# A change to a kernel

A Trainium2 kernel in raw Bass. Each change is traced through the code before it is run; then its result is given, and at the end why.

## The inputs

The reference program's inputs, by name, type and shape:

~~~text
x: float32 [2, 256, 256]
ctx_768: float32 [2, 4096, 192]
mask_BxS_bf1: bool [2, 256]
mask_BxS2_bf1: bool [2, 4096]
L0_xattn_Wq: float32 [256, 256]
L0_xattn_bq: float32 [256]
L0_xattn_Wk: float32 [192, 256]
L0_xattn_bk: float32 [256]
L0_xattn_Wv: float32 [192, 256]
L0_xattn_bv: float32 [256]
L0_xattn_Wo: float32 [256, 256]
L0_xattn_bo: float32 [256]
L0_attn_Uq: float32 [8, 32, 32]
L0_attn_Vq: float32 [8, 32, 32]
L0_attn_bq: float32 [8, 32]
L0_attn_Uk: float32 [8, 32, 32]
L0_attn_Vk: float32 [8, 32, 32]
L0_attn_bk: float32 [8, 32]
L0_attn_Uv: float32 [8, 32, 32]
L0_attn_Vv: float32 [8, 32, 32]
L0_attn_bv: float32 [8, 32]
L0_ffn_gate_w: float32 [16, 256]
L0_ffn_w1: float32 [16, 256, 128]
L0_ffn_w3: float32 [16, 256, 128]
L0_ffn_w2: float32 [16, 128, 256]
L1_xattn_Wq: float32 [256, 128]
L1_xattn_Wk: float32 [192, 128]
L1_xattn_Wv: float32 [192, 256]
L1_xattn_W_film_in: float32 [256, 512]
L1_xattn_b_film_in: float32 [512]
L1_xattn_W_film_out: float32 [256, 512]
L1_xattn_b_film_out: float32 [512]
L1_xattn_g_norm_in: float32 [256]
L1_xattn_b_norm_in: float32 [256]
L1_xattn_g_norm_out: float32 [256]
L1_xattn_b_norm_out: float32 [256]
L1_xattn_g_ffn: float32 [256]
L1_xattn_b_ffn: float32 [256]
L1_xattn_W1: float32 [256, 1024]
L1_xattn_b1: float32 [1024]
L1_xattn_W2: float32 [1024, 256]
L1_xattn_b2: float32 [256]
L1_xattn_log_dt: float32 [256]
L1_xattn_A_re: float32 [256, 64]
L1_xattn_A_im: float32 [256, 64]
L1_xattn_C_re: float32 [256, 64]
L1_xattn_C_im: float32 [256, 64]
L1_xattn_D_skip: float32 [256]
L1_xattn_mod_gate: float32 []
L1_attn_W_Q: float32 [8, 256, 32]
L1_attn_W_K: float32 [8, 256, 32]
L1_attn_W_V: float32 [8, 256, 32]
L1_attn_W_G: float32 [256, 256]
L1_attn_W_O: float32 [256, 256]
L1_attn_gn_weight: float32 [256]
L1_attn_gn_bias: float32 [256]
L1_ffn_W: float32 [32, 256, 256]
L1_ffn_b: float32 [32, 256]
L1_ffn_ids: int32 [8]
L1_ffn_weights: float32 [8]
~~~

## The kernel

This version passes the check below. Parts that the changes do not touch are left out, as marked.

~~~python
import math
import numpy as np
import concourse.bass as bass
from concourse import mybir
F32 = mybir.dt.float32
BF16 = mybir.dt.bfloat16
F32R = mybir.dt.float32r
I32 = mybir.dt.int32
U8 = mybir.dt.uint8
BYTES = {F32: 4, F32R: 4, BF16: 2, I32: 4, U8: 1}
ALU = mybir.AluOpType
ACT = mybir.ActivationFunctionType
AX = mybir.AxisListType
P = 128
D = 256
DC = 192
DCM = DC - P
NB = 2
S = 256
T = NB * S
NT = T // P
S2 = 4096
H0, D0 = 16, 16
BLK = 512
# ... lines 25 to 33 left out
EPS = 1e-5
class Flag:
    def __init__(self, sem, base):
        self.sem, self.base, self.n = sem, base, 0
    def up(self, ins, by=1):
        self.n += by
        return ins.then_inc(self.sem, by)
    def at(self, n):
        return self.sem, self.base + n
class Steps:
    def __init__(self, eng, own):
        self.eng, self.own, self.last = eng, own, None
    def do(self, ins, flag=None):
        flag = flag or self.own
        flag.up(ins)
        self.last = flag
    def wait(self):
        if self.last:
            self.eng.wait_ge(*self.last.at(self.last.n))
    def then(self, ins, flag=None):
        self.do(ins, flag)
        self.wait()
# ... lines 56 to 71 left out
def build(nc, ins, out):
    pe, act, dve, pool, sp = nc.tensor, nc.scalar, nc.vector, nc.gpsimd, nc.sync
# ... lines 74 to 76 left out
    def sb(name, shape, dt=F32):
        size = -(-math.prod(shape[1:]) * BYTES[dt] // 32) * 32
        spot[0] += size
        assert spot[0] <= END, (name, spot[0] - END)
        return nc.alloc_sbuf_tensor_at(name, shape, dt, offset=spot[0] - size)
    def phase_begins(at=None):
        marks.append(spot[0])
        spot[0] = spot[0] if at is None else at
        flags.append([])
    def phase_ends():
        nc.all_engine_barrier()
        spot[0] = marks.pop()
        idle.extend((f.sem, f.base + f.n) for f in flags.pop())
    def flag(name):
        f = Flag(*idle.pop(0)) if idle else Flag(nc.alloc_semaphore(name), 0)
        flags[-1].append(f)
        return f
    def run(*programs):
        with nc.allow_non_contiguous_dma(reason="short vectors and small transposed weights"):
            for program in programs:
                program()
    def row(name):
        return ins[name].rearrange("(a n) -> a n", a=1)
# ... lines 100 to 102 left out
    bank = nc.alloc_psum_tensor("bank", [P, 8, 512], F32)
    ident = sb("ident", [P, P])
# ... lines 105 to 108 left out
    xn = sb("xn", [P, NT, D])
    xT = sb("xT", [P, 2, T])
# ... lines 111 to 115 left out
    ln_var, ln_root, ln_made = flag("ln_var"), flag("ln_root"), flag("ln_made")
    turned, xT_made = flag("turned"), flag("xT_made")
    proj_made, x_added = flag("proj_made"), flag("x_added")
    vec = Steps(dve, flag("vec"))
# ... lines 120 to 129 left out
        ident_made.up(pool.affine_select(out=ident[:, :], in_=ident[:, :], compare_op=ALU.not_equal, fill=1.0,
                                         base=0, pattern=[[-1, P]], channel_multiplier=1))
    run(start_sync, start_pool, start_vector)
    def norm_stats(src):
        for i in range(NT):
            vec.do(dve.bn_stats(stats[:, i, :], src[:, i, :]))
        vec.wait()
        for i in range(NT):
            vec.do(dve.bn_aggr(mv[:, i, :], stats[:, i, :]))
        vec.wait()
# ... lines 140 to 146 left out
    def norm_vector(dst, src):
        norm_stats(src)
        norm_apply(dst, src)
    def norm_scalar(k):
        act.wait_ge(*ln_var.at(k + 1))
        ln_root.up(act.sqrt(rstd[:, :], rstd[:, :]))
    def turn_tensor(src, banks=(0, 1)):
        for kt in range(2):
            for i in range(NT):
                t = pe.transpose(bank[:, banks[kt], i * P:(i + 1) * P], src(i, kt), ident[:, :])
            turned.up(t)
    def turn_scalar(k, banks=(0, 1)):
        for kt in range(2):
            act.wait_ge(*turned.at(2 * k + kt + 1))
            xT_made.up(act.copy(xT[:, kt, :], bank[:, banks[kt], :]))
    def project_tensor(srcT, w, bias, first_bank):
        for i in range(NT):
            for kt in range(2):
                t = pe.matmul(bank[:, first_bank + i, 0:D], srcT[:, kt, i * P:(i + 1) * P], w[:, kt, :],
                              start=(kt == 0), stop=(kt == 1 and bias is None))
            if bias is not None:
                t = pe.matmul(bank[:, first_bank + i, 0:D], ones[0:1, 0:P], bias, start=False, stop=True)
            proj_made.up(t)
    def add_vector(k, first_bank):
        for i in range(NT):
            dve.wait_ge(*proj_made.at(NT * k + i + 1))
            vec.do(dve.tensor_tensor(x[:, i, :], bank[:, first_bank + i, 0:D], x[:, i, :], ALU.add), x_added)
    def tokens_of(a):
        return lambda i, kt: a[:, i, kt * P:(kt + 1) * P]
# ... lines 176 to 214 left out
        for dst, src in zip(wch, (are, aim)):
# ... lines 216 to 234 left out
        for k, dst in enumerate(s4_dst):
# ... lines 236 to 274 left out
    def keys_sync():
# ... lines 276 to 283 left out
        for name, at, n in WEIGHTS:
# ... lines 285 to 288 left out
        for n in range(NBLK):
# ... lines 290 to 292 left out
            cols = slice(blk * BLK, (blk + 1) * BLK)
# ... lines 294 to 418 left out
    def keys_tensor():
# ... lines 420 to 428 left out
        def turn_tokens(kt):
            if kt == 0:
                pe.wait_ge(*ln_made.at(4))
            else:
                pe.wait_ge(*xT_made.at(1))
# ... lines 434 to 436 left out
        def queries(mt):
            pe.wait_ge(*wq_in.at(32))
            pe.wait_ge(*xT_made.at(2))
# ... lines 440 to 479 left out
    G = 8
# ... lines 481 to 582 left out
    def heads_sync():
# ... lines 584 to 589 left out
        def load_keys(p, q):
            if p >= 2:
                sp.wait_ge(*st_made.at(UNITS * (p - 2) + 8 * (q + 1)))
            cols = slice(q * 1024, (q + 1) * 1024)
# ... lines 594 to 611 left out
    def heads_tensor():
        def max_step(p, u):
            at, c, qt = place[p, u], u // 2, u % 2
# ... lines 615 to 643 left out
        def scores(p, j):
            at = UNITS * p + 2 * j
            if j == 0:
                pe.wait_ge(*max_read.at(place[p, "rows"] + 1))
            if at >= 2:
                pe.wait_ge(*p_made.at(at - 1))
            for c in range(2):
                k0 = (2 * j + c) * P
                for a in range(2):
                    rows = slice(HALF_P * a, HALF_P * a + NROW)
                    t = pe.matmul(bank[:, 4 + (at + a) % 3, c * S:(c + 1) * S], ks[p % 2][rows, k0:k0 + P],
                                  qs[p % 3][rows, :], start=True, stop=True)
                    if c:
                        st_made.up(t)
        def weigh(p, g, a):
            at = UNITS * p + 4 * g
            b, h = p // (H0 // 2), 2 * p % H0 + a
            pe.wait_ge(*p_made.at(at + 3 + a))
            if g == 0 and a == 0 and p:
                pe.wait_ge(*oT_copied.at(p))
            for c in range(4):
                t = pe.matmul(bank[32 * c:32 * c + VW, 7, a * S:(a + 1) * S], V[:, b * NCH + 4 * g + c, h, :],
                              pT[:, (at + 2 * (c // 2) + a) % 8, c % 2 * S:(c % 2 + 1) * S],
                              start=(g == 0 and a == 0), stop=(g == G - 1 and a == 1))
            pv_made.up(t)
# ... lines 669 to 675 left out
        for at in range(place[1, LEAD - 1] + 1):
            pass_on(*passing[at])
        for p in range(NP_):
            for j in range(16):
# ... lines 680 to 684 left out
                if j % 2 and (p or j > 1):
                    last = G * p + j // 2 - 1
# ... lines 687 to 693 left out
        pe.wait_ge(*xT_made.at(4))
# ... lines 695 to 720 left out
    def heads_vector():
        def max_step(p, u):
            at, c, qt = place[p, u], u // 2, u % 2
# ... lines 724 to 726 left out
            if u == 15:
                dve.wait_ge(*max_read.at(at + 1))
                nmax_made.up(dve.tensor_reduce(nmax[:, :, :].rearrange("p t (a m) -> p a t m", a=2)[:, :, :, MAX_ROW],
                                               rmax[p % 2][:, :, :, :], AX.X, ALU.max, negate=True))
        def copy_rows(p):
            at = place[p, "rows"]
            dve.wait_ge(*max_made.at(at + 1))
            for a in range(2):
                r = HALF_P * a + MAX_ROW
                t = dve.tensor_copy(qs[p % 3][r:r + 1, :], bank[r:r + 1, 2 * (at % 2), 0:S])
            max_read.up(t)
        def divide(p):
# ... lines 739 to 743 left out
            den_made.up(dve.reciprocal(rden[:, :, :], o[:, :, :, D0]))
            dve.wait_ge(*den_made.at(p + 1))
            for a in range(2):
                for qt in range(2):
                    t = dve.tensor_scalar(ao[:, p, a, qt, :], o[:, a, qt, 0:D0], rden[:, a, qt:qt + 1], None, ALU.mult)
# ... lines 749 to 751 left out
        for q in range(4):
            fold_made.up(dve.tensor_copy(fold[32 * q:32 * q + 32, :], ident[0:32, 0:VW]))
# ... lines 754 to 762 left out
        for i in range(NT):
            b, qt = i // 2, i % 2
            aoc_made.up(dve.tensor_copy(aoc[:, i, :].rearrange("p (h a d) -> p h a d", h=H0 // 2, a=2),
                                        ao[:, b * H0 // 2:(b + 1) * H0 // 2, :, qt, :]))
        add_vector(0, 2)
    run(heads_sync, powers_pool, heads_vector, heads_scalar, heads_tensor)
    phase_ends()
    phase_ends()
    HA, DA = 8, 32
    phase_begins()
# ... lines 773 to 779 left out
    sA = sb("sA", [P, HA, S])
# ... lines 781 to 788 left out
    def low_sync():
        sp.wait_ge(*low_zeroed.at(6))
        low_in.up(sp.dma_start(lowbv[:, :], ins["L0_attn_bv"].rearrange("h d -> (h d)").rearrange("(a n) -> a n", a=1)), 16)
        for k, c in enumerate("qkv"):
            for h in range(HA):
                r = slice((h % 4) * DA, (h % 4 + 1) * DA)
                low_in.up(sp.dma_start(lowV[c][r, h // 4, r], ins["L0_attn_V" + c][h, :, :].rearrange("r d -> d r")), 16)
                low_in.up(sp.dma_start(lowU[c][r, h // 4, r], ins["L0_attn_U" + c][h, :, :].rearrange("d r -> r d")), 16)
            for m in range(2):
                low_in.up(sp.dma_start(lowb[:, k, m:m + 1],
                                       ins["L0_attn_b" + c][4 * m:4 * m + 4, :].rearrange("h (d a) -> (h d) a", a=1)), 16)
# ... lines 800 to 804 left out
    def low_tensor():
        def score_tile(i):
            for h in range(HA):
                r = slice((h % 4) * DA, (h % 4 + 1) * DA)
                t = pe.matmul(bank[:, h % 4, (h // 4) * S:(h // 4 + 1) * S], qk["q"][r, h // 4, i * P:(i + 1) * P],
                              qk["k"][r, h // 4, i // 2 * S:(i // 2 + 1) * S], start=True, stop=True)
            sA_scored.up(t)
        pe.wait_ge(*ln_made.at(4 * 2))
        turn_tensor(tokens_of(xn))
        pe.wait_ge(*low_in.at(16 * (1 + 3 * (2 * HA + 2))))
        pe.wait_ge(*xT_made.at(6))
        for k, c in enumerate("qkv"):
            for m in range(2):
                low_mid.up(pe.matmul(bank[:, 2 + m, :], lowV[c][:, m, :], xT[:, m, :], start=True, stop=True))
# ... lines 819 to 833 left out
        for i in range(NT):
# ... lines 835 to 838 left out
            for h in range(HA):
                for k in range(2):
                    t = pe.transpose(bank[:, 4 + h // 2, (h % 2) * S + k * P:(h % 2) * S + (k + 1) * P],
                                     sA[:, h, k * P:(k + 1) * P], ident[:, :])
# ... lines 843 to 851 left out
    def low_scalar():
        def exps(i):
# ... lines 854 to 856 left out
            for h in range(HA):
                sA_made.up(act.activation(sA[:, h, :], bank[:, h % 4, (h // 4) * S:(h // 4 + 1) * S], ACT.Exp,
                                          bias=mA[:, h:h + 1]))
        norm_scalar(1)
        turn_scalar(2)
        for k in range(3):
            for m in range(2):
                act.wait_ge(*low_mid.at(2 * k + m + 1))
                lowT_made.up(act.copy(lowT[:, m, :], bank[:, 2 + m, :]))
        act.wait_ge(*lowv_made.at(1))
        act.wait_ge(*vA_one.at(1))
        for i in range(NT):
            b, h = 6 + i // 2, (i % 2) * D
            vA_made.up(act.copy(vA[:, i, :, 0:DA], bank[:, b, h:h + D].rearrange("p (h d) -> p h d", h=HA)))
        for i in range(NT):
            exps(i)
    def low_vector():
        norm_vector(xn, x)
        dve.wait_ge(*low_in.at(16 * (1 + 3 * (2 * HA + 2))))
        for k, c in enumerate("qk"):
# ... lines 877 to 880 left out
        def maxima(i):
# ... lines 882 to 884 left out
            mA_made.up(dve.tensor_reduce(mA[:, :], bank[:, 0:4, :].rearrange("p c (a k) -> p a c k", a=2), AX.X, ALU.max,
                                         negate=True))
        maxima(0)
        for i in range(NT):
# ... lines 889 to 895 left out
            vec.then(dve.reciprocal(rA[:, :], o[:, :, DA]))
# ... lines 897 to 900 left out
        vec.wait()
    run(low_pool, low_sync, low_vector, low_scalar, low_tensor)
    phase_ends()
    NE, FI, TOP, PAD = 16, 128, 4, 4
    phase_begins()
# ... lines 906 to 919 left out
        flag(n) for n in ("gate_in", "gw_turned", "gwT_made", "lg_made", "nm_made", "prob_made", "gu_made", "gate_done",
                          "hid_done", "y_made", "y_added"))
    def moe_sync():
        gate_in.up(sp.dma_start(gwr[:, :], ins["L0_ffn_gate_w"]), 16)
        for e in range(NE):
            if e >= 4:
                sp.wait_ge(*y_made.at(e - 3))
            for k, w in enumerate((ins["L0_ffn_w1"], ins["L0_ffn_w3"])):
                w_in[e % 4].up(sp.dma_start(w13[e % 4][:, k, :, :], w[e].rearrange("(k p) i -> p k i", p=P)), 16)
            w_in[e % 4].up(sp.dma_start(w2e[e % 4][:, :], ins["L0_ffn_w2"][e]), 16)
    def moe_tensor():
        pe.wait_ge(*ln_made.at(4 * 3))
        turn_tensor(tokens_of(xn))
        pe.wait_ge(*gate_in.at(16))
        for kt in range(2):
            t = pe.transpose(bank[:, 2, kt * NE:(kt + 1) * NE], gwr[:, kt * P:(kt + 1) * P], ident[0:NE, 0:NE])
        gw_turned.up(t)
        pe.wait_ge(*gwT_made.at(1))
        pe.wait_ge(*xT_made.at(8))
        for i in range(NT):
            for kt in range(2):
                t = pe.matmul(bank[:, 3, i * NE:(i + 1) * NE], xT[:, kt, i * P:(i + 1) * P], gwT[:, kt, :],
                              start=(kt == 0), stop=(kt == 1))
        lg_made.up(t)
        def up(e):
            j = e % 2
            pe.wait_ge(*w_in[e % 4].at(48 * (e // 4 + 1)))
            if e >= 2:
                pe.wait_ge(*hid_done.at(e - 1))
            for k in range(2):
                for kt in range(2):
                    t = pe.matmul(bank[:, 2 * j + k, :], w13[e % 4][:, k, kt, :], xT[:, kt, :], start=(kt == 0), stop=(kt == 1))
            gu_made.up(t)
# ... lines 953 to 967 left out
    def moe_scalar():
        norm_scalar(2)
        turn_scalar(3)
# ... lines 971 to 978 left out
    def moe_vector():
        norm_vector(xn, x)
# ... lines 981 to 984 left out
        nm_made.up(dve.tensor_reduce(nm[:, :], lg[:, :, :], AX.X, ALU.max, negate=True))
# ... lines 986 to 988 left out
        vec.then(dve.reciprocal(den[:, :], den[:, :]))
        for i in range(NT):
            vec.do(dve.tensor_scalar(prob[:, i, 0:NE], prob[:, i, 0:NE], den[:, i:i + 1], None, ALU.mult))
        vec.wait()
        for i in range(NT):
            vec.do(dve.max(best[:, i, :], prob[:, i, :]))
        vec.wait()
        for k in range(PAD):
            vec.do(dve.memset(best[:, :, TOP + k:TOP + k + 1], -1.0 - k))
        vec.wait()
        for i in range(NT):
            vec.do(dve.match_replace(rest[:, i, :], best[:, i, :], prob[:, i, :], 0.0))
        vec.then(dve.tensor_reduce(den[:, :], best[:, :, 0:TOP], AX.X, ALU.add))
        vec.do(dve.reciprocal(den[:, :], den[:, :]))
        vec.then(dve.tensor_tensor(weight[:, :, :], prob[:, :, 0:NE], rest[:, :, 0:NE], ALU.subtract))
        for i in range(NT):
            vec.do(dve.tensor_scalar(weight[:, i, :], weight[:, i, :], den[:, i:i + 1], None, ALU.mult))
        vec.wait()
# ... lines 1007 to 1026 left out
    run(moe_sync, moe_vector, moe_scalar, moe_tensor)
    phase_ends()
    H1, D1, KTOP = 4, 32, 32
    phase_begins()
# ... lines 1031 to 1034 left out
    phase_begins()
    tabs = sb("tabs", [P, 4, 2, S])
    KT = sb("KT", [P, 2, D])
    wq1 = sb("wq1", [P, 2, P])
    m8 = sb("m8", [NB, S2], U8)
    mrow = sb("mrow", [NB, S2], BF16)
    q1f, q1r, q1p = sb("q1f", [P, T]), sb("q1r", [P, T]), sb("q1p", [P, 3, T], BF16)
    kst = sb("kst", [P, LA, 2, 32])
    mask_d = nc.dram_tensor("mask_d", [NB, S2], BF16).ap()
    q1_parts_d = nc.dram_tensor("q1_parts_d", [NB * P, 3, S], BF16).ap()
    K_d = nc.dram_tensor("K_d", [S, D], F32).ap()
# ... lines 1046 to 1049 left out
    def prep_sync():
        wq1_in.up(sp.dma_start(wq1[:, :, :], halves("L1_xattn_Wq")), 16)
        mask_in.up(sp.dma_start(m8[:, :], ins["mask_BxS2_bf1"]), 16)
        for k in range(2):
            tabs_in.up(sp.dma_start(tabs[:, k, :, :], ins["dft"][k].rearrange("(t p) n -> p t n", p=P)), 16)
        sp.wait_ge(*q1_split.at(1))
        for b in range(NB):
            q1_stored.up(sp.dma_start(q1_parts_d[b * P:(b + 1) * P, :, :], q1p[:, :, b * S:(b + 1) * S]), 16)
# ... lines 1058 to 1069 left out
    def prep_tensor():
        pe.wait_ge(*ln_made.at(4 * 4))
        turn_tensor(tokens_of(xt))
        pe.wait_ge(*wq1_in.at(16))
        pe.wait_ge(*xT_made.at(10))
        for kt in range(2):
            t = pe.matmul(bank[:, 2, :], wq1[:, kt, :], xT[:, kt, :], start=(kt == 0), stop=(kt == 1))
        q1_made.up(t)
        pe.wait_ge(*powers_made.at(1))
        for t_ in range(2):
            hs = slice(t_ * NSTATE, (t_ + 1) * NSTATE)
# ... lines 1081 to 1098 left out
    def prep_scalar():
        norm_scalar(3)
        turn_scalar(4)
        norm_scalar(4)
        act.wait_ge(*K_made.at(1))
        for q in range(4):
            rows = slice(32 * q, 32 * q + LB)
            kst_act.up(act.copy(kst[rows, :, 0, :].rearrange("p a g -> p g a"), kp[rows, 0, :, :]))
        for c in range(2):
            act.wait_ge(*Kf_made.at(c + 1))
            Kf_copied.up(act.copy(Kf[:, c, :, :].rearrange("p f d -> p (f d)"), bank[:, 4 + c, :]))
    def prep_vector():
        norm_vector(xt, x)
        vec.wait()
        norm_vector(xh, xt)
        dve.wait_ge(*q1_made.at(1))
        vec.then(dve.tensor_scalar(q1f[:, :], bank[:, 2, :], 1.0 / math.sqrt(D1), None, ALU.mult))
# ... lines 1116 to 1119 left out
        for q in range(4):
            rows = slice(32 * q, 32 * q + LB)
            kst_dve.up(dve.tensor_copy(kst[rows, :, 1, :].rearrange("p a g -> p g a"), kp[rows, 1, :, :]))
    run(prep_sync, prep_vector, prep_scalar, prep_tensor)
    phase_ends()
    phase_begins()
    NTL, NGRP = NB * 2 * H1, NB * 2
# ... lines 1127 to 1134 left out
    qA = sb("qA", [P, NB * H1, S], BF16)
    mq = sb("mq", [P, S2 // 2], BF16)
    qB = sb("qB", [P, NB * H1, S], BF16)
    pick = [sb(f"pick{r}", [P, P], BF16) for r in range(2 * NB)]
# ... lines 1139 to 1148 left out
    over_i = [sb(f"over_i{j}", [1, 1], I32) for j in range(2)]
# ... lines 1150 to 1153 left out
    aT = [xT[:, j, :].rearrange("p (c q) -> p c q", c=4) for j in range(2)]
    c0 = xn[:, :, 0:DC]
    tm8 = sb("tm8", [P, NT], U8)
    tmask = sb("tmask", [P, NT])
    ctxn_d = ins["ctx_768"].rearrange("b (c p) d -> b p c d", p=P)
# ... lines 1159 to 1185 left out
    def best_sync():
        def load_keys(b, h):
# ... lines 1188 to 1190 left out
            for s, part in enumerate((0, 1, 2, 0)):
# ... lines 1192 to 1194 left out
        mask1_in.up(sp.dma_start(mq[0:2 * NB, :], mask_d.rearrange("b (a n) -> (b a) n", a=2)), 16)
        qd = q1_parts_d.rearrange("(m d) s q -> d m s q", d=D1)
        for s, part in enumerate((0, 0, 0, 2)):
# ... lines 1198 to 1202 left out
        tm_in.up(sp.dma_start(tm8[:, :], ins["mask_BxS_bf1"].rearrange("b (t p) -> p (b t)", p=P)), 16)
        next_keys = {2: 0, 4: 1, 7: 2, 10: 3}
        for at in range(NQ * NGRP):
# ... lines 1206 to 1210 left out
    def best_tensor():
        def piece(t, k, nth, cut):
            b, qt, h = t // 8, t // H1 % 2, t % H1
            q = slice(qt * P, (qt + 1) * P)
# ... lines 1215 to 1217 left out
            keys = [slice((2 * k + c) * 512, (2 * k + c + 1) * 512) for c in range(2)]
# ... lines 1219 to 1241 left out
        def turn_quad(grp, n):
# ... lines 1243 to 1250 left out
            for c in range(4):
                k0 = (4 * n + c) * P
                m = pe.transpose(bank[:, 6, c * P:(c + 1) * P], total[grp % 3][:, k0:k0 + P], ident[:, :])
# ... lines 1254 to 1264 left out
        pe.wait_ge(*consts_made.at(2 * NB + 1))
# ... lines 1266 to 1288 left out
        for k, (lo, n) in enumerate(((0, P), (P, DCM))):
            for i in range(NT):
                if k == 0:
                    pe.wait_ge(*c0_masked.at(i + 1))
                m = pe.transpose(bank[0:n, 4 + k, i * P:(i + 1) * P], c0[:, i, lo:lo + n], ident[:, :])
            c0_turned.up(m)
    def best_scalar():
        def copy_scores(t, k):
# ... lines 1297 to 1303 left out
            s_taken.up(act.copy(home(t)[:, k * 1024:(k + 1) * 1024], bank[:, b0:b0 + 2, :].rearrange("p c n -> p (c n)")))
# ... lines 1305 to 1316 left out
        def mark_below(t, k):
            if t:
                act.wait_ge(*s_made.at(nth_cut(t - 1, k) + 1))
            part = slice(k * 1024, (k + 1) * 1024)
# ... lines 1321 to 1330 left out
        def copy_quad(grp, n):
# ... lines 1332 to 1335 left out
            aT_made.up(act.copy(xT[:, at % 2, :], bank[:, 6, :]))
        act.preload_act_table_set("natural_log_exp_and_others")
# ... lines 1338 to 1357 left out
        for k, n in enumerate((P, DCM)):
            act.wait_ge(*c0_turned.at(k + 1))
            c0T_made.up(act.copy(c0T[k][:, :], bank[0:n, 4 + k, :]))
    def best_vector():
# ... lines 1362 to 1366 left out
        def take8(dst, src, left, done):
            dve.wait_ge(*done.at(done.n))
            done.up(dve.max(dst, src))
            dve.wait_ge(*done.at(done.n))
            done.up(dve.match_replace(left, dst, src, LOW))
        def rounds(t):
# ... lines 1373 to 1378 left out
            dve.tensor_reduce(worst[:, :], cand[:, :, 7], AX.X, ALU.max)
# ... lines 1380 to 1405 left out
        def add_late(t, k):
            part = slice(k * 1024, (k + 1) * 1024)
# ... lines 1408 to 1420 left out
        for r in range(2 * NB):
            consts_made.up(dve.tensor_copy(pick[r][:, :], identb[:, r:r + 1].to_broadcast([P, P])))
# ... lines 1423 to 1440 left out
    def best_pool():
# ... lines 1442 to 1444 left out
        for t in range(LATE):
# ... lines 1446 to 1448 left out
            for k in range(4):
                part = slice(k * 1024, (k + 1) * 1024)
# ... lines 1451 to 1454 left out
    run(best_sync, best_pool, best_vector, best_scalar, best_tensor)
    phase_ends()
# ... lines 1457 to 1459 left out
    phase_begins()
    tabs = sb("film_tabs", [P, 4, 2, S])
# ... lines 1462 to 1472 left out
    Xf = sb("Xf", [P, 2, 2, NB, D])
    Yf = sb("Yf", [P, 2, 2, NB, D])
    tmpf = sb("tmpf", [P, NB, D])
    xt2 = sb("xt2", [P, NT, D])
    ffh = sb("ffh", [P, MT, T])
    VEC = {n: vecs[:, k, :] for k, n in enumerate(NAMES)}
# ... lines 1479 to 1483 left out
    def film_sync():
        film_in.up(sp.dma_start(wv1[:, :], ins["L1_xattn_Wv"][0:P, :]), 16)
        film_in.up(sp.dma_start(wv2[:, :], ins["L1_xattn_Wv"][P:DC, :]), 16)
        film_in.up(sp.dma_start(mgate[:, :], ins["L1_xattn_mod_gate"].rearrange("(a n) -> a n", a=1).to_broadcast([P, 1])), 16)
        for k, n in enumerate(("in", "out")):
            film_in.up(sp.dma_start(film[:, k, :, :], halves("L1_xattn_W_film_" + n)), 16)
            film_in.up(sp.dma_start(bfilm[:, k, :], row("L1_xattn_b_film_" + n)), 16)
        for k in range(4):
            film_tabs_in.up(sp.dma_start(tabs[:, k, :, :], ins["dft"][k].rearrange("(t p) n -> p t n", p=P)), 16)
        for k, n in enumerate(NAMES):
            vecs_in.up(sp.dma_start(vecs[:, k, :], row("L1_xattn_" + n).to_broadcast([P, D])), 16)
        ff_in.up(sp.dma_start(W1[:, :, :], halves("L1_xattn_W1")), 16)
        ff_in.up(sp.dma_start(W2[:, :, :], halves("L1_xattn_W2")), 16)
        ff_in.up(sp.dma_start(b2[:, :], row("L1_xattn_b2")), 16)
        ff_in.up(sp.dma_start(b1[:, :], ins["L1_xattn_b1"].rearrange("(k p) -> p k", p=P)), 16)
    def film_tensor():
# ... lines 1500 to 1504 left out
        for k in range(2):
            if k:
                pe.wait_ge(*mod_copied.at(NT))
            for i in range(NT):
                for kt in range(2):
                    pe.matmul(bank[:, 4 + i, :], ctT[:, kt, i * P:(i + 1) * P], film[:, k, kt, :], start=(kt == 0), stop=False)
                mod_made.up(pe.matmul(bank[:, 4 + i, :], ones[0:1, 0:P], bfilm[0:1, k, :], start=False, stop=True))
        xhv = xh[:, :, :].rearrange("p (b t) d -> p t b d", b=NB)
# ... lines 1513 to 1521 left out
        for nt in range(2):
            for k, (c, ft) in enumerate(((0, 0), (0, 1), (1, 0), (1, 1))):
# ... lines 1524 to 1527 left out
        turn_tensor(tokens_of(xh), banks=(2, 3))
        pe.wait_ge(*ff_in.at(64))
        pe.wait_ge(*xT_made.at(12))
        for m in range(MT):
            if m >= 2:
                pe.wait_ge(*ffh_made.at(m - 1))
            for kt in range(2):
                t = pe.matmul(bank[:, 2 + m % 2, :], W1[:, kt, m * P:(m + 1) * P], xT[:, kt, :], start=(kt == 0), stop=(kt == 1))
# ... lines 1536 to 1542 left out
    def film_scalar():
        for m in range(2):
            act.wait_ge(*ct_made.at(m + 1))
            ctT_made.up(act.copy(ctT[:, m, :], bank[:, m, :]))
# ... lines 1547 to 1551 left out
        for c in range(2):
            for ft in range(2):
                act.wait_ge(*Xf_made.at(2 * c + ft + 1))
                Xf_copied.up(act.copy(Xf[:, c, ft, :, :].rearrange("p b d -> p (b d)"), bank[:, c * 2 + ft, :]))
        norm_scalar(5)
        turn_scalar(5, banks=(2, 3))
# ... lines 1558 to 1561 left out
        norm_scalar(6)
    def film_vector():
        def affine(dst, src, g, b, i):
            vec.then(dve.tensor_tensor(dst[:, i, :], src[:, i, :], VEC[g], ALU.mult))
            vec.then(dve.tensor_tensor(dst[:, i, :], dst[:, i, :], VEC[b], ALU.add))
        def modulate(dst, k, i):
            vec.then(dve.scalar_tensor_tensor(dst[:, i, :], mod[:, k, i, 0:D], 1.0, dst[:, i, :], ALU.add, ALU.mult))
            vec.then(dve.tensor_tensor(dst[:, i, :], dst[:, i, :], mod[:, k, i, D:2 * D], ALU.add))
# ... lines 1570 to 1576 left out
        for ft in range(2):
            kb = [Kf[:, c, ft:ft + 1, :].to_broadcast([P, NB, D]) for c in range(2)]
            Xc, Xs = (Xf[:, c, ft, :, :] for c in range(2))
            for c, (a0, a1, op) in enumerate(((kb[0], kb[1], ALU.subtract), (kb[1], kb[0], ALU.add))):
                vec.then(dve.tensor_tensor(Yf[:, c, ft, :, :], Xc, a0, ALU.mult))
                vec.then(dve.tensor_tensor(tmpf[:, :, :], Xs, a1, ALU.mult))
                vec.then(dve.tensor_tensor(Yf[:, c, ft, :, :], Yf[:, c, ft, :, :], tmpf[:, :, :], op), Yf_made)
        dve.wait_ge(*y_back.at(1))
        for i in range(NT):
            b, nt = i // 2, i % 2
            vec.then(dve.tensor_tensor(xh[:, i, :], xh[:, i, :], VEC["D_skip"], ALU.mult))
            vec.then(dve.tensor_tensor(xh[:, i, :], bank[:, nt, b * D:(b + 1) * D], xh[:, i, :], ALU.add))
            modulate(xh, 1, i)
            vec.then(dve.tensor_tensor(xt2[:, i, :], xh[:, i, :], xt[:, i, :], ALU.add))
        norm_vector(xh, xt2)
        vec.wait()
        for i in range(NT):
            vec.then(dve.tensor_tensor(xh[:, i, :], xh[:, i, :], VEC["g_ffn"], ALU.mult))
            vec.then(dve.tensor_tensor(xh[:, i, :], xh[:, i, :], VEC["b_ffn"], ALU.add), hf_made)
        for i in range(NT):
            dve.wait_ge(*ff_down.at(i + 1))
            vec.then(dve.tensor_tensor(xt2[:, i, :], bank[:, 4 + i, 0:D], xt2[:, i, :], ALU.add))
        dve.wait_ge(*xT_made.at(12))
        norm_vector(xh, xt2)
        vec.wait()
        for i in range(NT):
            affine(xh, xh, "g_norm_out", "b_norm_out", i)
            vec.then(dve.tensor_tensor(x[:, i, :], x[:, i, :], xh[:, i, :], ALU.add))
    run(film_sync, film_vector, film_scalar, film_tensor)
# ... lines 1606 to 1611 stand in the diff
    rtab = sb("rtab", [P, 4, 2, S])
    rmask = sb("rmask", [P, 3, P])
    gnv = sb("gnv", [P, 2, D])
    qkr = {c: sb(f"qkr_{c}", [P, 2, T]) for c in "QK"}
# ... lines 1616 to 1629 stand in the diff
    def ret_sync():
        for c in "QKV":
            for k in range(2):
                ret_in.up(sp.dma_start(wr_[c][:, k, :].rearrange("p (h e) -> p h e", h=HR),
                                       ins["L1_attn_W_" + c][:, k * P:(k + 1) * P, :].rearrange("h p e -> p h e")), 16)
        for c in "GO":
            ret_in.up(sp.dma_start(wr_[c][:, :, :], halves("L1_attn_W_" + c)), 16)
        for k in range(4):
# ... lines 1638 to 1649 stand in the diff
        pe.wait_ge(*ret_in.at(16 * NRET))
        pe.wait_ge(*swapped.at(4))
        pe.wait_ge(*xT_made.at(14))
        for n, c in enumerate("QK"):
            for m in range(2):
                if n:
                    pe.wait_ge(*rot_done.at(m + 1))
                for k, w in enumerate((wr_[c], wsw[c])):
                    for kt in range(2):
                        t = pe.matmul(bank[:, 2 * m + k, :], w[:, kt, m * P:(m + 1) * P], xT[:, kt, :],
                                      start=(kt == 0), stop=(kt == 1))
                rot_made.up(t)
        for i in range(NT):
            for k, c in enumerate("VG"):
                for kt in range(2):
# ... lines 1665 to 1694 stand in the diff
        for i in range(NT):
# ... lines 1696 to 1709 stand in the diff
            for par in range(2):
                swapped.up(dve.tensor_copy(wsw[c][:, :, :].rearrange("p k (e two) -> p (k e) two", two=2)[:, :, par],
                                           wr_[c][:, :, :].rearrange("p k (e two) -> p (k e) two", two=2)[:, :, 1 - par]))
        for n, c in enumerate("QK"):
            for m in range(2):
                dve.wait_ge(*rot_made.at(2 * n + m + 1))
                ctab, stab = (rtab[:, 2 * n + k, m:m + 1, :].to_broadcast([P, NB, S]) for k in range(2))
                turned_q, raw_c, raw_s, part = (a.rearrange("p (b s) -> p b s", b=NB) for a in (
                    qkr[c][:, m, :], bank[:, 2 * m, :], bank[:, 2 * m + 1, :], rtmp[:, :]))
# ... lines 1719 to 1805 stand in the diff
    from concourse.bass_utils import run_bass_kernel_spmd as _run
    nc = _bacc.Bacc("TRN2", target_bir_lowering=False, num_devices=1)
    arrays, aps = {}, {}
    for name in inputs:
        a = _np.ascontiguousarray(inputs[name])
        if a.shape == ():
            a = a.reshape(1)
        if a.dtype == _np.bool_:
            a = a.view(_np.uint8)
        arrays["in_" + name] = a
        aps[name] = nc.dram_tensor("in_" + name, a.shape, mybir.dt.from_np(a.dtype), kind="ExternalInput").ap()
    for name, a in constants().items():
        arrays["in_" + name] = a
        aps[name] = nc.dram_tensor("in_" + name, a.shape, mybir.dt.from_np(a.dtype), kind="ExternalInput").ap()
    out = nc.dram_tensor("out_x", (NB, S, D), F32, kind="ExternalOutput").ap()
    build(nc, aps, out)
    r = _run(nc, [arrays], core_ids=[0])
    return r.results[0]["out_x"]
~~~

## The check

Each version is built for the chip and then run in the instruction-level simulator with its race detector on. The run must end, and the outputs must be finite and agree with the reference within bounds. A version can fail by a data race, a semaphore race, a deadlock, NaN or inf, wrong values, a read of memory that it has not written, or a refusal by the build. The simulator fills memory that was never written with NaN and refuses most reads of bytes that still belong to an earlier tile.

## Change 1, to the kernel above

~~~diff
--- before.py
+++ after.py
@@ -1606,6 +1606,8 @@
     phase_ends()
     phase_ends()
     HR, DR = 8, 32
+    NQD = 2 * NB
+    KA = 8
     phase_begins()
     wr_ = {c: sb(f"wr_{c}", [P, 2, D]) for c in "QKVGO"}
     wsw = {c: sb(f"wsw_{c}", [P, 2, D]) for c in "QK"}
@@ -1616,14 +1618,24 @@
     rtmp = sb("rtmp", [P, T])
     vr = sb("vr", [P, NT, D])
     gr = sb("gr", [P, NT, D])
-    sR = [sb(f"sR{j}", [P, 3, P]) for j in range(2)]
+    gnw, gnb = sb("gnw", [P, NT, D]), sb("gnb", [P, NT, D])
+    sR = [sb(f"sR{j}", [P, 4, 3, P]) for j in range(2)]
     yr = sb("yr", [P, NT, HR, DR])
-    gm, gv = sb("gm", [P, NT * HR]), sb("gv", [P, NT * HR])
-    ysq = sb("ysq", [P, NT * HR, DR])
+    gm, gv = sb("gm", [P, NT, HR]), sb("gv", [P, NT, HR])
+    ysq = sb("ysq", [P, 2 * HR, DR])
+    ids = sb("ids", [1, KA], I32)
+    wts = sb("wts", [P, KA])
+    wsel = sb("wsel", [P, KA, 2, D])
+    bsel = sb("bsel", [1, KA, D])
+    wmix = sb("wmix", [P, 2, D])
+    wmT = sb("wmT", [P, 2, D])
+    bmix = sb("bmix", [1, D])
     ret_in, rmask_one, rmask_made, swapped, rot_made, rot_done, vg_made, vg_copied = (flag(n) for n in (
         "ret_in", "rmask_one", "rmask_made", "swapped", "rot_made", "rot_done", "vg_made", "vg_copied"))
-    r_scored, r_masked, r_weighed, yr_copied, gv_made, gv_root, yr_made = (flag(n) for n in (
-        "r_scored", "r_masked", "r_weighed", "yr_copied", "gv_made", "gv_root", "yr_made"))
+    r_scored, r_masked, r_weighed, yr_copied, gv_made, gv_root, yr_made, gn_made = (flag(n) for n in (
+        "r_scored", "r_masked", "r_weighed", "yr_copied", "gv_made", "gv_root", "yr_made", "gn_made"))
+    ids_in, wsel_in, mixed, mix_turned, wmT_made, stored = (flag(n) for n in (
+        "ids_in", "wsel_in", "mixed", "mix_turned", "wmT_made", "stored"))
     NRET = 6 + 2 + 4 + 2
     def flat(a, i):
         return a[:, i, :, :].rearrange("p h d -> p (h d)")
@@ -1638,12 +1650,27 @@
             ret_in.up(sp.dma_start(rtab[:, k, :, :], ins["rotary"][k].rearrange("(t p) n -> p t n", p=P)), 16)
         for k, n in enumerate(("weight", "bias")):
             ret_in.up(sp.dma_start(gnv[:, k, :], row("L1_attn_gn_" + n).to_broadcast([P, D])), 16)
+        ids_in.up(sp.dma_start(ids[:, :], row("L1_ffn_ids")), 16)
+        ids_in.up(sp.dma_start(wts[:, :], row("L1_ffn_weights").to_broadcast([P, KA])), 16)
+        sp.wait_ge(*ids_in.at(32))
+        for k in range(KA):
+            a = sp.value_load(ids[0:1, k:k + 1], min_val=0, max_val=31)
+            wsel_in.up(sp.dma_start(wsel[:, k, :, :], ins["L1_ffn_W"][bass.ds(a, 1), :, :]
+                                    .rearrange("a (t p) d -> p (a t) d", p=P)), 16)
+            wsel_in.up(sp.dma_start(bsel[:, k, :], ins["L1_ffn_b"][bass.ds(a, 1), :]), 16)
+        sp.wait_ge(*x_added.at(3 * NT))
+        stored.up(sp.dma_start(out.rearrange("b (t p) d -> p (b t) d", p=P), x[:, :, :]), 16)
+        sp.wait_ge(*stored.at(16))
     def ret_pool():
         rmask_one.up(pool.memset(rmask[:, :, :], 1.0))
         pool.wait_ge(*rmask_one.at(1))
         for k in (0, 2):
             rmask_made.up(pool.affine_select(out=rmask[:, k, :], in_=rmask[:, k, :], compare_op=ALU.is_ge, fill=0.0, base=0,
                                              pattern=[[1, P]], channel_multiplier=-1))
+        pool.wait_ge(*ret_in.at(16 * NRET))
+        pool.wait_ge(*vg_copied.at(2 * NT))
+        for k, dst in enumerate((gnw, gnb)):
+            gn_made.up(pool.tensor_tensor(dst[:, :, :], gr[:, :, :], gnv[:, k:k + 1, :].to_broadcast([P, NT, D]), ALU.mult))
     def ret_tensor():
         pe.wait_ge(*ln_made.at(4 * 8))
         turn_tensor(tokens_of(xn))
@@ -1665,30 +1692,49 @@
                     t = pe.matmul(bank[:, 4 + i, k * D:(k + 1) * D], xT[:, kt, i * P:(i + 1) * P], wr_[c][:, kt, :],
                                   start=(kt == 0), stop=(kt == 1))
             vg_made.up(t)
+        def scores(n):
+            b, m = n // 2, n % 2
+            if n:
+                pe.wait_ge(*r_masked.at(n))
+            for lo, w, at in ((0, 2 * P, 0), (P, P, 2 * P)):
+                for h in range(4):
+                    r = slice(h * DR, (h + 1) * DR)
+                    t = pe.matmul(bank[:, h, at:at + w], qkr["K"][r, m, b * S + lo:b * S + lo + P],
+                                  qkr["Q"][r, m, b * S + lo:b * S + lo + w], start=True, stop=True)
+            r_scored.up(t)
+        def weigh(n):
+            b, m = n // 2, n % 2
+            pe.wait_ge(*r_masked.at(n + 1))
+            for h in range(4):
+                cols = slice((4 * m + h) * DR, (4 * m + h + 1) * DR)
+                s = sR[n % 2]
+                vv = [vr[:, b * 2 + kt, cols] for kt in range(2)]
+                o = [bank[:, 4 + 2 * b + qt, cols] for qt in range(2)]
+                pe.matmul(o[0], s[:, h, 0, :], vv[0], start=True, stop=True)
+                pe.matmul(o[1], s[:, h, 1, :], vv[0], start=True, stop=False)
+                t = pe.matmul(o[1], s[:, h, 2, :], vv[1], start=False, stop=True)
+            r_weighed.up(t)
         pe.wait_ge(*rot_done.at(4))
+        scores(0)
         pe.wait_ge(*vg_copied.at(2 * NT))
-        for b in range(NB):
-            for h in range(HR):
-                n, j = b * HR + h, h % 2
-                if n >= 2:
-                    pe.wait_ge(*r_masked.at(n - 1))
-                rs = slice((h % 4) * DR, (h % 4 + 1) * DR)
-                def kq(c, lo, w):
-                    return qkr[c][rs, h // 4, b * S + lo:b * S + lo + w]
-                pe.matmul(bank[:, j, 0:2 * P], kq("K", 0, P), kq("Q", 0, 2 * P), start=True, stop=True)
-                r_scored.up(pe.matmul(bank[:, j, 2 * P:3 * P], kq("K", P, P), kq("Q", P, P), start=True, stop=True))
-                pe.wait_ge(*r_masked.at(n + 1))
-                if b and h == 0:
-                    pe.wait_ge(*yr_copied.at(2))
-                vv = [vr[:, b * 2 + kt, h * DR:(h + 1) * DR] for kt in range(2)]
-                o = [bank[:, 2 + qt, h * DR:(h + 1) * DR] for qt in range(2)]
-                pe.matmul(o[0], sR[j][:, 0, :], vv[0], start=True, stop=True)
-                pe.matmul(o[1], sR[j][:, 1, :], vv[0], start=True, stop=False)
-                r_weighed.up(pe.matmul(o[1], sR[j][:, 2, :], vv[1], start=False, stop=True))
-        pe.wait_ge(*yr_made.at(NT))
+        for n in range(NQD):
+            if n + 1 < NQD:
+                scores(n + 1)
+            weigh(n)
+        pe.wait_ge(*mixed.at(1))
+        for kt in range(2):
+            for ot in range(2):
+                t = pe.transpose(bank[:, 2 + kt, ot * P:(ot + 1) * P], wmix[:, ot, kt * P:(kt + 1) * P], ident[:, :])
+            mix_turned.up(t)
+        pe.wait_ge(*yr_made.at(NB))
         turn_tensor(lambda i, kt: flat(yr, i)[:, kt * P:(kt + 1) * P])
         pe.wait_ge(*xT_made.at(16))
         project_tensor(xT, wr_["O"], None, 4)
+        pe.wait_ge(*ln_made.at(4 * 9))
+        turn_tensor(tokens_of(xn))
+        pe.wait_ge(*wmT_made.at(2))
+        pe.wait_ge(*xT_made.at(18))
+        project_tensor(xT, wmT, bmix[0:1, :], 4)
     def ret_scalar():
         norm_scalar(7)
         turn_scalar(6)
@@ -1696,14 +1742,32 @@
             act.wait_ge(*vg_made.at(i + 1))
             vg_copied.up(act.copy(vr[:, i, :], bank[:, 4 + i, 0:D]))
             vg_copied.up(act.activation(gr[:, i, :], bank[:, 4 + i, D:2 * D], ACT.Silu))
+        act.preload_act_table_set("sqrt_and_others")
         for b in range(NB):
-            act.wait_ge(*r_weighed.at(HR * (b + 1)))
-            for qt in range(2):
-                yr_copied.up(act.copy(flat(yr, b * 2 + qt), bank[:, 2 + qt, 0:D]))
-        act.wait_ge(*gv_made.at(1))
-        gv_root.up(act.sqrt(gv[:, :], gv[:, :]))
+            act.wait_ge(*r_weighed.at(2 * (b + 1)))
+            yr_copied.up(act.copy(yr[:, 2 * b:2 * b + 2, :, :].rearrange("p t h d -> p t (h d)"), bank[:, 4 + 2 * b:6 + 2 * b, 0:D]))
+            act.wait_ge(*gv_made.at(b + 1))
+            gv_root.up(act.sqrt(gv[:, 2 * b:2 * b + 2, :], gv[:, 2 * b:2 * b + 2, :]))
+        for kt in range(2):
+            act.wait_ge(*mix_turned.at(kt + 1))
+            wmT_made.up(act.copy(wmT[:, kt, :], bank[:, 2 + kt, 0:D]))
         turn_scalar(7)
+        norm_scalar(8)
+        turn_scalar(8)
     def ret_vector():
+        wm = wmix[:, :, :].rearrange("p t d -> p (t d)")
+        def mix():
+            dve.wait_ge(*wsel_in.at(16 * 2 * KA))
+            vec.then(dve.tensor_scalar(wm, wsel[:, 0, :, :].rearrange("p t d -> p (t d)"), wts[:, 0:1], None, ALU.mult))
+            vec.then(dve.tensor_scalar(bmix[:, :], bsel[:, 0, :], wts[0:1, 0:1], None, ALU.mult))
+            for k in range(1, KA):
+                last = mixed if k == KA - 1 else None
+                vec.then(dve.scalar_tensor_tensor(wm, wsel[:, k, :, :].rearrange("p t d -> p (t d)"), wts[:, k:k + 1], wm,
+                                                  ALU.mult, ALU.add))
+                vec.then(dve.scalar_tensor_tensor(bmix[:, :], bsel[:, k, :], wts[0:1, k:k + 1], bmix[:, :],
+                                                  ALU.mult, ALU.add), last)
+                if k in (3, 5):
+                    yield
         norm_vector(xn, x)
         dve.wait_ge(*ret_in.at(16 * NRET))
         for c in "QK":
@@ -1719,87 +1783,41 @@
                 vec.then(dve.tensor_tensor(turned_q, raw_c, ctab, ALU.mult))
                 vec.then(dve.tensor_tensor(part, raw_s, stab, ALU.mult))
                 vec.then(dve.tensor_tensor(qkr[c][:, m, :], qkr[c][:, m, :], rtmp[:, :], ALU.add), rot_done)
+        mixing = mix()
         dve.wait_ge(*rmask_made.at(2))
-        for n in range(NB * HR):
-            j = n % 2
+        for n in range(NQD):
             dve.wait_ge(*r_scored.at(n + 1))
             if n >= 2:
                 dve.wait_ge(*r_weighed.at(n - 1))
-            r_masked.up(dve.tensor_tensor(sR[j][:, :, :].rearrange("p c q -> p (c q)"), bank[:, j, 0:3 * P],
-                                          rmask[:, :, :].rearrange("p c q -> p (c q)"), ALU.mult))
-        y3 = yr[:, :, :, :].rearrange("p t h d -> p (t h) d")
-        def per_head(a):
-            return a[:, :].rearrange("p (n a) -> p n a", a=1).to_broadcast([P, NT * HR, DR])
-        dve.wait_ge(*yr_copied.at(4))
-        vec.then(dve.tensor_reduce(gm[:, :], y3, AX.X, ALU.add))
-        vec.then(dve.tensor_scalar(gm[:, :], gm[:, :], 1.0 / DR, None, ALU.mult))
-        vec.then(dve.tensor_tensor(y3, y3, per_head(gm), ALU.subtract))
-        vec.then(dve.tensor_tensor(ysq[:, :, :], y3, y3, ALU.mult))
-        vec.then(dve.tensor_reduce(gv[:, :], ysq[:, :, :], AX.X, ALU.add))
-        gv_made.up(dve.tensor_scalar(gv[:, :], gv[:, :], 1.0 / DR, EPS, ALU.mult, ALU.add))
-        dve.wait_ge(*gv_root.at(1))
-        vec.then(dve.reciprocal(gv[:, :], gv[:, :]))
-        vec.then(dve.tensor_tensor(y3, y3, per_head(gv), ALU.mult))
-        for i in range(NT):
-            vec.then(dve.tensor_tensor(flat(yr, i), flat(yr, i), gnv[:, 0, :], ALU.mult))
-            vec.then(dve.tensor_tensor(flat(yr, i), flat(yr, i), gnv[:, 1, :], ALU.add))
-            vec.then(dve.tensor_tensor(flat(yr, i), flat(yr, i), gr[:, i, :], ALU.mult), yr_made)
+            r_masked.up(dve.tensor_tensor(sR[n % 2][:, :, :, :].rearrange("p h c q -> p h (c q)"), bank[:, 0:4, 0:3 * P],
+                                          rmask[:, :, :].rearrange("p (a c) q -> p a (c q)", a=1).to_broadcast([P, 4, 3 * P]),
+                                          ALU.mult))
+            next(mixing, None)
+        def per_head(a, b):
+            return a[:, 2 * b:2 * b + 2, :].rearrange("p t (h a) -> p (t h) a", a=1).to_broadcast([P, 2 * HR, DR])
+        for b in range(NB):
+            y3 = yr[:, 2 * b:2 * b + 2, :, :].rearrange("p t h d -> p (t h) d")
+            y2 = yr[:, 2 * b:2 * b + 2, :, :].rearrange("p t h d -> p t (h d)")
+            m2, v2 = (a[:, 2 * b:2 * b + 2, :].rearrange("p t h -> p (t h)") for a in (gm, gv))
+            dve.wait_ge(*yr_copied.at(b + 1))
+            vec.then(dve.tensor_reduce(m2, y3, AX.X, ALU.add))
+            vec.then(dve.tensor_scalar(m2, m2, 1.0 / DR, None, ALU.mult))
+            vec.then(dve.tensor_tensor(y3, y3, per_head(gm, b), ALU.subtract))
+            vec.then(dve.tensor_tensor(ysq[:, :, :], y3, y3, ALU.mult))
+            vec.then(dve.tensor_reduce(v2, ysq[:, :, :], AX.X, ALU.add))
+            gv_made.up(dve.tensor_scalar(v2, v2, 1.0 / DR, EPS, ALU.mult, ALU.add))
+            if b == 0:
+                dve.wait_ge(*gn_made.at(2))
+            dve.wait_ge(*gv_root.at(b + 1))
+            vec.then(dve.reciprocal(v2, v2))
+            vec.then(dve.tensor_tensor(y3, y3, per_head(gv, b), ALU.mult))
+            vec.then(dve.tensor_tensor(y2, y2, gnw[:, 2 * b:2 * b + 2, :], ALU.mult))
+            vec.then(dve.tensor_tensor(y2, y2, gnb[:, 2 * b:2 * b + 2, :], ALU.add), yr_made)
         add_vector(1, 4)
+        vec.wait()
+        norm_vector(xn, x)
+        add_vector(2, 4)
     run(ret_sync, ret_pool, ret_vector, ret_scalar, ret_tensor)
-    phase_ends()
-    KA = 8
-    phase_begins()
-    ids = sb("ids", [1, KA], I32)
-    wts = sb("wts", [P, KA])
-    wsel = sb("wsel", [P, KA, 2, D])
-    bsel = sb("bsel", [1, KA, D])
-    wmix = sb("wmix", [P, 2, D])
-    wmT = sb("wmT", [P, 2, D])
-    bmix = sb("bmix", [1, D])
-    ids_in, wsel_in, mixed, mix_turned, wmT_made, stored = (flag(n) for n in (
-        "ids_in", "wsel_in", "mixed", "mix_turned", "wmT_made", "stored"))
-    def adapt_sync():
-        ids_in.up(sp.dma_start(ids[:, :], row("L1_ffn_ids")), 16)
-        ids_in.up(sp.dma_start(wts[:, :], row("L1_ffn_weights").to_broadcast([P, KA])), 16)
-        sp.wait_ge(*ids_in.at(32))
-        for k in range(KA):
-            a = sp.value_load(ids[0:1, k:k + 1], min_val=0, max_val=31)
-            wsel_in.up(sp.dma_start(wsel[:, k, :, :], ins["L1_ffn_W"][bass.ds(a, 1), :, :]
-                                    .rearrange("a (t p) d -> p (a t) d", p=P)), 16)
-            wsel_in.up(sp.dma_start(bsel[:, k, :], ins["L1_ffn_b"][bass.ds(a, 1), :]), 16)
-        sp.wait_ge(*x_added.at(3 * NT))
-        stored.up(sp.dma_start(out.rearrange("b (t p) d -> p (b t) d", p=P), x[:, :, :]), 16)
-        sp.wait_ge(*stored.at(16))
-    def adapt_tensor():
-        pe.wait_ge(*ln_made.at(4 * 9))
-        turn_tensor(tokens_of(xn))
-        pe.wait_ge(*mixed.at(1))
-        for kt in range(2):
-            for ot in range(2):
-                t = pe.transpose(bank[:, 2 + kt, ot * P:(ot + 1) * P], wmix[:, ot, kt * P:(kt + 1) * P], ident[:, :])
-            mix_turned.up(t)
-        pe.wait_ge(*wmT_made.at(2))
-        pe.wait_ge(*xT_made.at(18))
-        project_tensor(xT, wmT, bmix[0:1, :], 4)
-    def adapt_scalar():
-        norm_scalar(8)
-        turn_scalar(8)
-        for kt in range(2):
-            act.wait_ge(*mix_turned.at(kt + 1))
-            wmT_made.up(act.copy(wmT[:, kt, :], bank[:, 2 + kt, 0:D]))
-    def adapt_vector():
-        wm = wmix[:, :, :].rearrange("p t d -> p (t d)")
-        norm_vector(xn, x)
-        dve.wait_ge(*wsel_in.at(16 * 2 * KA))
-        vec.then(dve.tensor_scalar(wm, wsel[:, 0, :, :].rearrange("p t d -> p (t d)"), wts[:, 0:1], None, ALU.mult))
-        vec.then(dve.tensor_scalar(bmix[:, :], bsel[:, 0, :], wts[0:1, 0:1], None, ALU.mult))
-        for k in range(1, KA):
-            last = mixed if k == KA - 1 else None
-            vec.then(dve.scalar_tensor_tensor(wm, wsel[:, k, :, :].rearrange("p t d -> p (t d)"), wts[:, k:k + 1], wm,
-                                              ALU.mult, ALU.add))
-            vec.then(dve.scalar_tensor_tensor(bmix[:, :], bsel[:, k, :], wts[0:1, k:k + 1], bmix[:, :], ALU.mult, ALU.add), last)
-        add_vector(2, 4)
-    run(adapt_sync, adapt_vector, adapt_scalar, adapt_tensor)
 def kernel(**inputs):
     import numpy as _np
     import concourse.bacc as _bacc
~~~

### Trace

1. Hunks in order.
 - Constants: `NQD = 4` and `KA = 8` move up.
 - Buffers: `gnw`, `gnb`, four-head `sR`, reshaped `gm`/`gv`, halved `ysq`, and the adapter buffers now share the retention phase. New flag `gn_made`; six adapter flags move in.
 - `ret_sync`: adapter loads and the output store are appended.
 - `ret_pool`: two products, `gr*gnv`, on GpSimd.
 - `ret_tensor`: scores go to banks 0-3, four heads a time; weighing goes to banks 4-7; the mix transposes use banks 2-3; the second projection uses banks 4-7.
 - `ret_scalar`: table preload, per-batch copy and root, `wmT` copy, `norm_scalar(8)`, `turn_scalar(8)`.
 - `ret_vector`: generator `mix`, four masks, per-batch norm, second layer norm and add. The barrier and the adapter programs go.

2. Space. Per partition: `wr_` 10240, `wsw` 4096, `rtab` 8192, `rmask` 1536, `gnv` 2048, `qkr` 8192, `rtmp` 2048, `vr` and `gr` 8192, `gnw` and `gnb` 8192, `sR` 2·6144 = 12288, `yr` 4096, `ysq` 2048, `wsel` 16384, `bsel` 8192, `wmix` and `wmT` 4096, `bmix` 1024. The sum is near 101000 bytes. The printed persistent tensors add a few times 4096. `END` is left out, but SBUF offers about 208 KiB on trn2, so the distance is large.

3. Scores layout. Query: does `sR[:, h, c, :]` hold what `weigh` expects? The list `((0, 2 * P, 0), (P, P, 2 * P))` puts keys 0-127 by queries 0-255 at columns 0:256 and keys 128-255 by queries 128-255 at 256:384. `weigh` uses slot 0 for `o[0]` and slots 1 and 2 for `o[1]`. Head 4m+h lies at rows 32h of plane m, and its V columns are `(4 * m + h) * DR`. The old `h % 4`, `h // 4` indexing is the same map.

4. Row tiles. The four heads start at rows 0, 32, 64, 96 and can run concurrently. The Trainium skill's PSUM page says different row tiles must not write one bank at once. Here bank h is written only by row tile h, in both passes. The second `start=True` clears bits of the bank, not data, and nothing accumulates there.

5. Accumulation in `weigh`. For one head, `o[1]` opens with `start=True` and closes with the next matmul. The next head's `start=True` in that bank comes after the group is complete. `o[0]` is in another bank. Finished columns keep their data, so n=0 and n=1 together fill columns 0:256 of banks 4 and 5.

6. Mask loop by hand.
 - PE: `scores(0)` after `rot_done.at(4)`, which frees banks 0-3. Then `scores(1)` waits `r_masked.at(1)`, `weigh(0)` waits 1, `scores(2)` waits 2, `weigh(1)` waits 2, `scores(3)` waits 3, `weigh(2)` waits 3, `weigh(3)` waits 4.
 - DVE: mask 0 needs `r_scored` 1; mask 1 needs 2; mask 2 needs 3 and `r_weighed` 1; mask 3 needs 4 and `r_weighed` 2.
 - Mask 2 rewrites `sR[0]` after `weigh(0)`; mask 3 rewrites `sR[1]` after `weigh(1)`. `scores(2)` precedes mask 2 and needs only mask 1. There is no cycle.

7. Mask operands. Output is [128, 4, 384]; the bank slice `bank[:, 0:4, 0:3 * P]` is [128, 4, 384]; `rmask` becomes [128, 1, 384] broadcast to 4. Only one input is in PSUM, and the output is fp32 in SBUF. `rmask_made.at(2)` covers the mask, plane 1 included through `rmask_one`.

8. Generator. The first `next` waits `wsel_in` 256, runs k=0..3 and yields; the second runs 4 and 5 and yields; the third runs 6 and 7 and raises `mixed`, returning the default; the fourth returns `None`. So `mixed` reaches 1 before mask 3. Each `vec.then` waits on its result, so the last `bmix` step follows the last `wm` step. Could `wts` be unread yet? SP waits `ids_in.at(32)` before it issues any `wsel` load, so `wsel_in` covers it. SP waits on no engine until `x_added`, so this wait cannot block.

9. Banks 4-7. V/G results lie there; PE waits `vg_copied.at(8)` before `weigh(0)`. ACT copies banks 4,5 at `r_weighed` 2 while PE writes 6,7, and banks 6,7 at 4. The output projection rewrites 4-7 after `yr_made.at(2)`, which DVE raises after `yr_copied` 1 and 2.

10. ACT and DVE handshake. ACT: copy b=0, wait `gv_made` 1, root, copy b=1, wait `gv_made` 2, root. DVE reaches `gv_made` after all masks; those need only PE, and PE never waits on ACT there beyond `vg_copied`. ACT then takes `mix_turned` 1 and 2, which PE produces before it waits for `yr_made`. The preload of `sqrt_and_others` follows the last Silu, and the skill's ScalarE page says copy is in every set.

11. GpSimd product. `pool.tensor_tensor` reads `gr` and `gnv`, both SBUF; the waits are `ret_in.at(16 * NRET)` and `vg_copied.at(8)`. DVE waits `gn_made.at(2)` before using `gnw` and `gnb`. Algebra: (y·w + b)·g = y·(g·w) + g·b, so the value is kept to rounding.

12. Per-batch norm shapes. `y3` is [128, 16, 32], `m2` and `v2` [128, 16], `per_head` [128, 16, 32], `ysq` [128, 16, 32], `y2` [128, 2, 256]. Batch 1 reuses `ysq` after waited steps. `yr_made` rises once per batch, 2 in all, and PE waits for `NB` = 2.

13. Mix transposes write banks 2,3. Their last readers were mask 3, and `weigh(3)` waited `r_masked` 4. ACT copies them to `wmT`; PE waits `wmT_made.at(2)` before using it. ACT reads 2,3 while PE may write 0,1: separate banks.

14. Removed barrier, second layer norm. Does `norm_vector(xn, x)` read a complete `x`? `add_vector(1, 4)` leaves `vec.last = x_added` at 8, and `vec.wait()` waits for it. `xn` was last read by the transposes before `rot_made`, which DVE waited on. Those transposes also waited `ln_made.at(32)`, so the first norm's reads of its temporaries are finished. The body of `norm_apply` is left out, but its counts continue: this is the ninth call, matching `ln_made.at(36)` and `norm_scalar(8)`.

15. Second projection. PE waits `ln_made.at(36)`, after DVE finished reading banks 4-7. Banks 0,1 were freed by `xT_made.at(16)`. ACT writes `xT` after `turned` 17 and 18, which follow the output projection's matmuls in program order. `proj_made` reaches 12 and `x_added` 12 = `3 * NT`, so the store sees the final `x`. Its DVE writes come after PE's wait for all of the norm's outputs.

16. Weighing. No fault was found. The riskiest new access is the second write of banks 4-7 with no barrier between; `pe.wait_ge(*ln_made.at(4 * 9))` closes it. What remains open is in unprinted lines such as `norm_apply`. The forecast is a pass.

Verdict before the run: it passes the check (chance of passing: 88 in 100).

### Result

The version passed the check. It also gave the right result on a Trainium2 chip.

## Why change 1 passed

A near version failed with a data race:

~~~text
RaceCondition: Single-core race (core 0)
READ(x_53) without proper synchronization with prior op WRITE(x_53) which is DVE instruction #1735, but this READ is only synchronized with DVE instructions through #1734.
Prior Instruction I-15118 : DVE TensorTensor wait:S[proj_made]>=5 out=[dt.float32@x_53_set:[[1024, 128], [1, 256]]] in=[dt.float32@bank_set+2048:[[4096, 128], [1, 256]], dt.float32@x_53_set:[[1024, 128], [1, 256]]] op=AluOpType.add  update:S[x_added]++1
Current Instruction I-15125 : DVE BNStats out=[dt.float32@stats_56_set:[[24, 128], [1, 6]]] in=[dt.float32@x_53_set:[[1024, 128], [1, 256]]]  update:S[vec]++1
~~~

From that version to this one:

~~~diff
--- before.py
+++ after.py
@@ -1815,4 +1815,5 @@
             vec.then(dve.tensor_tensor(y2, y2, gnb[:, 2 * b:2 * b + 2, :], ALU.add), yr_made)
         add_vector(1, 4)
+        vec.wait()
         norm_vector(xn, x)
         add_vector(2, 4)
~~~

The place that could most easily break is the second layer norm in `ret_vector`. The change removes the `phase_ends()` that stood between `add_vector(1, 4)` and `norm_vector(xn, x)`, and with it `nc.all_engine_barrier()`, which ordered the adds into `x` before the next reads. Both now run back to back on VectorE. `add_vector` issues its four adds with `vec.do`, which increments `x_added` but waits for nothing. The added `vec.wait()` waits on the last flag used, `x_added` at 8, so all four adds are complete before `bn_stats` reads `x`.

The near version lacks only that line. Its message names the pair: I-15118, the TensorTensor add with `proj_made` >= 5 reading the bank at +2048, which is i=0 of `add_vector(1, 4)`, and I-15125, the BNStats reading the same 256 columns of `x_53`, synchronized only through #1734.

The deciding rule fits the message: a VectorE read of what VectorE wrote needs, between the two, a wait that covers the write or an explicit drain. The VectorE page agrees that a same-engine read-after-write is not made safe by the DRAIN, but it also says one intervening DVE op removed the stale read. Here three DVE instructions, adds or `bn_stats`, stand between each add and its read, so the near version is likely harmless on a chip; that was not run.

The trace in hindsight. Step 14 decided it: it asks whether `norm_vector(xn, x)` reads a complete `x` and closes that with `vec.wait()` on `x_added` at 8, the line the near version lacks. Step 16 ranks the rewrite of banks 4-7 as the riskiest access, though it cites the same line; the near run failed on `x`.

No step that decides the verdict is false. Two details are loose: step 1 says that `NQD` moves up, while the diff adds it new, and step 10 says that the masks need only PE, while the mask loop also waits for `rmask_made` and, through `mix`, for `wsel_in`, which steps 7 and 8 cover. Step 2 rests on the left-out `END` and persistent tensors, step 14 on the left-out body of `norm_apply`; the build and run settle both, for this version. The result also settles the bank reuse of steps 9, 13 and 15, and the chip run gave the right result.

To carry over. When phases are merged and a barrier removed, check each VectorE read of a buffer whose last VectorE writes were issued without a wait, and find the wait that covers those writes, or the explicit drain, that replaces the barrier.
